# A change to a kernel

A Trainium2 kernel in raw Bass. Each change is traced through the code before it is run; then its result is given, and at the end why.

## The inputs

From the reference program:

~~~python
kernel_name = 'mk_decoder_preln_d2_seqx_r2_93de48'
~~~

The reference program's inputs, by name, type and shape:

~~~text
x: float32 [2, 2048, 512]
ctx_1024: float32 [2, 77, 512]
mask_BxSxS2_ff1: float32 [2, 2048, 77]
L0_attn_Wq: float32 [512, 512]
L0_attn_bq: float32 [512]
L0_attn_Wk: float32 [512, 512]
L0_attn_bk: float32 [512]
L0_attn_Wv: float32 [512, 512]
L0_attn_bv: float32 [512]
L0_xattn_Wq: float32 [512, 512]
L0_xattn_bq: float32 [512]
L0_xattn_Wk: float32 [512, 512]
L0_xattn_bk: float32 [512]
L0_xattn_Wv: float32 [512, 512]
L0_xattn_bv: float32 [512]
L0_ffn_qweights: int32 [6, 512, 512]
L0_ffn_scales: float32 [6, 512, 32]
L0_ffn_biases: float32 [6, 512]
L0_ffn_lora_a: float32 [6, 32, 512]
L0_ffn_lora_b: float32 [6, 512, 32]
L0_ffn_ln_gamma: float32 [3, 512]
L0_ffn_ln_beta: float32 [3, 512]
L1_attn_Wq: float32 [512, 512]
L1_attn_bq: float32 [512]
L1_attn_Wk: float32 [512, 512]
L1_attn_bk: float32 [512]
L1_attn_Wv: float32 [512, 512]
L1_attn_bv: float32 [512]
L1_attn_k_kernel: float32 [512, 1024]
L1_attn_k_D: float32 [512]
L1_attn_ssm_kernel: float32 [512, 1024]
L1_attn_D: float32 [512]
L1_attn_Wo: float32 [512, 512]
L1_attn_bo: float32 [512]
L1_xattn_Wq: float32 [512, 512]
L1_xattn_Wk: float32 [512, 512]
L1_xattn_Wv: float32 [512, 512]
L1_xattn_Wo: float32 [512, 512]
L1_ffn_gate_kernel: float32 [512, 64]
L1_ffn_w0: float32 [64, 512, 1024]
L1_ffn_w1: float32 [64, 512, 1024]
L1_ffn_wo: float32 [64, 1024, 512]
~~~

## The kernel

This version passes the check below. Parts that the changes do not touch are left out, as marked.

~~~python
import numpy as np
import concourse.bass as bass
from concourse import mybir
from contextlib import ExitStack
F32 = mybir.dt.float32
I32 = mybir.dt.int32
U32 = mybir.dt.uint32
ALU = mybir.AluOpType
ACT = mybir.ActivationFunctionType
AX = mybir.AxisListType
P = 128
B, S, D = 2, 2048, 512
N = B * S
KD = D // P
TJ = 4
CH = TJ * P
NC = N // CH
# ... lines 18 to 245 left out
        after = lambda b, g, it: b * NW + WIDE.index((g, it)) + 1
# ... lines 247 to 1094 left out
def stage_ffn(nc, st, nxt, x_in, x_out, bias, gamma, beta):
# ... lines 1096 to 1101 left out
    with st:
        ps = st.banks()
        xn = st.sb("xn", [P, 2, TJ, D])
        hT = st.sb("hT", [P, KD, N])
        w = st.sb("w", [P, 2, 2, KD, D])
        w_t = st.sb("w_t", [P, 3, HK, HW])
        w_s = st.sb("w_s", [P, 3, HK, HW])
        b0 = st.sb("b0", [P, NB, D])
        b1c = st.sb("b1c", [P, NB, KD])
        gam = st.sb("gam", [P, NB, KD])
        bet = st.sb("bet", [P, NB, KD])
        y = st.sb("y", [P, TJ, D])
        h_s = st.sb("h_s", [P, 2, 4, HK, P])
        bn = st.sb("bn", [P, 2, TJ, 6])
        mv = st.sb("mv", [P, 2, TJ, 2])
        rs = st.sb("rs", [P, 2, TJ])
        nm = st.sb("nm", [P, 2, TJ])
        bn2 = st.sb("bn2", [P, TJ, 6])
        mv2 = st.sb("mv2", [P, 2, 2, 2])
        rs2 = st.sb("rs2", [P, 2, 2])
        nm2 = st.sb("nm2", [P, 2, 2])
        half = st.sb("mhalf", [P, TJ])
        gT = st.sb("gT", [P, KD, CH])
        g_t = st.sb("g_t", [P, 3, HK, HW])
        half_set = st.sem("half_set")
        rows_in = st.sem("rows_in")
        b1_in = st.sem("b1_in")
        lora_mm = st.sem("lora_mm")
        scaled = st.sem("scaled")
        w_done = st.sem("w_done")
        w_t_done = st.sem("w_t_done")
        w_s_done = st.sem("w_s_done")
        g_t_done = st.sem("g_t_done")
        h_s_done = st.sem("h_s_done")
        bn_done = st.sem("bn_done")
        mv_done = st.sem("mv_done")
        var_done = st.sem("var_done")
        rs_done = st.sem("rs_done")
        xn_done = st.sem("xn_done")
        x_mm = st.sem("x_mm")
        hT_set = st.sem("hT_set")
        bn2_done = st.sem("bn2_done")
        mv2_done = st.sem("mv2_done")
        var2_done = st.sem("var2_done")
        rs2_done = st.sem("rs2_done")
        z_done = st.sem("z_done")
        g_mm = st.sem("g_mm")
        g_done = st.sem("g_done")
        p1_mm, p2_mm, p3_mm, p4_mm, p5_mm, p6_mm, p7_mm = (st.sem(f"p{i}_mm") for i in range(1, 8))
        c11_set, c12_set, c22_set = st.sem("c11_set"), st.sem("c12_set"), st.sem("c22_set")
        c11_done, c12_done, c21_done, c22_done = (st.sem(f"c{i}_done") for i in (11, 12, 21, 22))
        o_mm = st.sem("o_mm")
        o_done = st.sem("o_done")
        base_done = st.sem("base_done")
        stored = [st.sem("stored0"), st.sem("stored1")]
        block = st.ctx.enter_context(nc.Block())
        FIRST, SECOND, WHOLE = range(3)
        X2, X3, X4 = range(3)
        S1, S2, S4, S3 = range(4)
        TILES = (0, 2, 1, 3)
        LAST = (NB - 1) * NC
        units = [(FIRST, 0, tb) for tb in range(2)]
        for s in range(NS):
            if s + 1 < NS:
                units += [(FIRST, s + 1, tb) for tb in range(2)]
            units += [(SECOND if s < LAST else WHOLE, s, tb) for tb in range(2)]
        unit_at = {u: g for g, u in enumerate(units)}
        fast_before = [sum(k != WHOLE for k, _, _ in units[:g]) for g in range(len(units) + 1)]
        nth = lambda kind, s, tb: fast_before[unit_at[kind, s, tb]] + 1
        part = lambda s, u: s * TJ + u + 1
        seq = lambda s, j: s * TJ + TILES.index(j) + 1
        whole_part = lambda s, u: (s - LAST) * TJ + u + 1
        QUARTERS = [(b, i, k) for b in range(NB) for i in range(2) for k in range(KD)]
        at_step = {-1: list(range(KD, 2 * KD))}
        for n, (b, i, k) in enumerate(QUARTERS):
            if b:
                s = b * NC - 7 + k if i == 0 else b * NC - 3 + 2 * (k // 2)
                at_step.setdefault(s, []).append(n)
        tickets = {}
        def ticket(key):
            return tickets.setdefault(key, len(tickets))
# ... lines 1183 to 1194 stand in the diff
        def side_free(key):
            t = tickets[key] - 2
            if t < 0:
                return []
            k = ticket_key[t]
            return [{"x": lambda c, j: (hT_set, part(c, j)), "g": lambda s, j: (g_done, seq(s, j)), "l": lambda n: (w_done, n + 1)}[k[0]](*k[1:])]
        def rows(s, u=None):
            c = s % NC
            return slice(c * CH, (c + 1) * CH) if u is None else slice(c * CH + u * P, c * CH + (u + 1) * P)
        lora_bank = lambda n: n if n < KD else side_bank(("l", n))
        lo, hi = slice(0, HW), slice(HW, D)
        def chunk_set(s):
            n = nth(SECOND, s, 1)
            return [(c11_done, n), (c12_done, n), (c22_done, n), (c21_done, n)]
        @block.sync
        def _(sp):
            def load_x(c):
                if c >= 2:
                    sp.wait_ge(xn_done, part(c - 2, TJ - 1))
                    st.plain(sp)
                sp.dma_start(x[:, c % 2], chunk_rows(x_in, c)).then_inc(x_in_s[c % 2], 16)
            def load_w(b, i):
                n = 2 * b + i
                if n:
                    sp.wait_ge(scaled, KD * n)
                    st.plain(sp)
                if n > 1 and i == 0:
                    sp.wait_ge(lora_mm, KD * n)
                    st.plain(sp)
                st.load_w(sp, b, i)
            row = lambda v: v.rearrange("(o n) -> o n", o=1).to_broadcast([P, D])
            load_x(1)
            for b in range(NB):
                sp.dma_start(b0[:, b], row(bias[2 * b])).then_inc(rows_in, 16)
                for dst, v in ((b1c, bias[2 * b + 1]), (gam, gamma[b]), (bet, beta[b])):
                    sp.dma_start(dst[:, b], v.rearrange("(k p) -> p k", p=P), allow_slow_non_contiguous=True).then_inc(rows_in, 16)
            load_w(0, 1)
            sp.wait_ge(st.tail, 16 * TJ)
            st.plain(sp)
            load_x(2)
            load_x(3)
            load_w(1, 0)
            for c in range(4, NC):
                load_x(c)
            load_w(1, 1)
            load_w(2, 0)
            sp.wait_ge(c21_done, nth(FIRST, NC - 1, 1))
            st.plain(sp)
            sp.dma_start(b0[:, 0], row(bias[2 * NB - 1])).then_inc(b1_in, 16)
            load_w(2, 1)
            sp.wait_ge(xn_done, part(NC - 1, TJ - 1))
            st.plain(sp)
            for c in range(2):
                sp.dma_start(x[:, c], chunk_rows(x_in, c)).then_inc(x_in_s[c], 16)
            for c in range(NC):
                s = LAST + c
                if c < NC - 1:
                    sp.wait_ge(o_done, whole_part(s, TJ - 1))
                    st.plain(sp)
                    sp.dma_start(chunk_rows(x_out, c), xn[:, c % 2]).then_inc(stored[c % 2], 16)
                else:
                    for u in range(TJ):
                        sp.wait_ge(o_done, whole_part(s, u))
                        st.plain(sp)
                        sp.dma_start(chunk_rows(x_out, c)[:, u, :], xn[:, c % 2, u, :]).then_inc(nxt.tail, 16)
                if c == NC - 3:
                    sp.wait_ge(stored[0], 16)
                    st.plain(sp)
                    nxt.early(sp)
                if c + 2 < NC:
                    sp.wait_ge(base_done, c + 1)
                    st.plain(sp)
                    sp.dma_start(x[:, c % 2], chunk_rows(x_in, c + 2)).then_inc(x_in_s[c % 2], 16)
            sp.wait_ge(stored[0], 16 * (NC // 2))
            sp.wait_ge(stored[1], 16 * (NC // 2 - 1))
        @block.gpsimd
        def _(pool):
            pool.memset(half[:, :], -0.5).then_inc(half_set, 1)
            pool.wait_ge(half_set, 1)
            def rstd(c):
                p = c % 2
                pool.wait_ge(mv_done, part(c, TJ - 1))
                if c >= 2:
                    pool.wait_ge(xn_done, part(c - 2, TJ - 1))
                pool.tensor_scalar(rs[:, p], mv[:, p, :, 1], EPS, None, ALU.add).then_inc(var_done, 1)
                pool.tensor_scalar(nm[:, p], mv[:, p, :, 0], -1.0, None, ALU.mult).then_inc(var_done, 1)
                pool.wait_ge(var_done, 2 * c + 2)
                pool.tensor_tensor(rs[:, p], rs[:, p], half[:, :], ALU.pow).then_inc(rs_done, 1)
                pool.wait_ge(rs_done, 2 * c + 1)
                pool.tensor_tensor(nm[:, p], nm[:, p], rs[:, p], ALU.mult).then_inc(rs_done, 1)
            def rstd2(s, tb):
                n = 2 * s + tb
                pool.wait_ge(mv2_done, 2 * n + 2)
                if s:
                    pool.wait_ge(z_done, (s - 1) * TJ + 2 * tb + 2)
                pool.tensor_scalar(rs2[:, tb], mv2[:, tb, :, 1], EPS, None, ALU.add).then_inc(var2_done, 1)
                pool.tensor_scalar(nm2[:, tb], mv2[:, tb, :, 0], -1.0, None, ALU.mult).then_inc(var2_done, 1)
                pool.wait_ge(var2_done, 2 * n + 2)
                pool.tensor_tensor(rs2[:, tb], rs2[:, tb], half[:, 0:2], ALU.pow).then_inc(rs2_done, 1)
                pool.wait_ge(rs2_done, 2 * n + 1)
                pool.tensor_tensor(nm2[:, tb], nm2[:, tb], rs2[:, tb], ALU.mult).then_inc(rs2_done, 1)
            def mix_rows(s, tb):
                n = 4 * (2 * s + tb)
                if s < NC:
                    pool.wait_ge(hT_set, part(s, TJ - 1))
                else:
                    for done in chunk_set(s - NC):
                        pool.wait_ge(*done)
                if s:
                    pool.wait_ge(p7_mm, nth(FIRST, s - 1, tb))
                a11, a12 = hT[:, 0:HK, rows(s, tb)], hT[:, HK:KD, rows(s, tb)]
                a21, a22 = hT[:, 0:HK, rows(s, tb + 2)], hT[:, HK:KD, rows(s, tb + 2)]
                pool.tensor_tensor(h_s[:, tb, S1], a21, a22, ALU.add).then_inc(h_s_done, 1)
                pool.wait_ge(h_s_done, n + 1)
                pool.tensor_tensor(h_s[:, tb, S2], h_s[:, tb, S1], a11, ALU.subtract).then_inc(h_s_done, 1)
                pool.wait_ge(h_s_done, n + 2)
                pool.tensor_tensor(h_s[:, tb, S4], a12, h_s[:, tb, S2], ALU.subtract).then_inc(h_s_done, 1)
                pool.wait_ge(h_s_done, n + 3)
                pool.tensor_tensor(h_s[:, tb, S3], a11, a21, ALU.subtract).then_inc(h_s_done, 1)
            def mix_hidden(s):
                n = 4 * s
                if s == 0:
                    pool.wait_ge(st.tail, 16 * TJ)
                pool.wait_ge(g_done, part(s, TJ - 1))
                if s:
                    pool.wait_ge(p4_mm, nth(SECOND, s - 1, 1))
                g11, g12, g21, g22 = gT[:, 0:HK, lo], gT[:, 0:HK, hi], gT[:, HK:KD, lo], gT[:, HK:KD, hi]
                pool.tensor_tensor(g_t[:, X3], g22, g12, ALU.subtract).then_inc(g_t_done, 1)
                pool.wait_ge(g_t_done, n + 1)
                pool.tensor_tensor(g12, g12, g11, ALU.subtract).then_inc(g_t_done, 1)
                pool.wait_ge(g_t_done, n + 2)
                pool.tensor_tensor(g_t[:, X2], g22, g12, ALU.subtract).then_inc(g_t_done, 1)
                pool.wait_ge(g_t_done, n + 3)
                pool.tensor_tensor(g_t[:, X4], g21, g_t[:, X2], ALU.subtract).then_inc(g_t_done, 1)
            def base(c):
                pool.wait_ge(x_in_s[c % 2], 16 * (NC // 2 + c // 2 + 1))
                if c < 2:
                    pool.wait_ge(x_mm, part(NC - 2 + c, TJ - 1))
                    pool.wait_ge(b1_in, 16)
                else:
                    pool.wait_ge(stored[c % 2], 16 * (c // 2))
                pool.tensor_tensor(xn[:, c % 2], x[:, c % 2], b0[:, 0, :].unsqueeze(1).to_broadcast([P, TJ, D]), ALU.add).then_inc(base_done, 1)
            rstd(0)
            for tb in range(2):
                mix_rows(0, tb)
            rstd(1)
            for s in range(-1, NS):
                if 0 <= s < LAST:
                    mix_hidden(s)
                if s + 1 < NS:
                    rstd2(s + 1, 0)
# ... lines 1346 to 1355 stand in the diff
                if 0 <= c < NC:
                    base(c)
        @block.vector
        def _(dve):
            def row_stats(c, j):
                p = c % 2
                if j == 0:
                    dve.wait_ge(x_in_s[p], 16 * (c // 2 + 1))
                dve.bn_stats(bn[:, p, j, :], x[:, p, j, :]).then_inc(bn_done, 1)
            def row_moments(c):
                p = c % 2
                if c >= 2:
                    dve.wait_ge(rs_done, 2 * c - 2)
                    dve.wait_ge(xn_done, part(c - 2, TJ - 1))
                for j in range(TJ):
                    dve.wait_ge(bn_done, part(c, j))
                    dve.bn_aggr(mv[:, p, j, :], bn[:, p, j, :]).then_inc(mv_done, 1)
            def dequantise(n):
                b, i, k = QUARTERS[n]
                if k == 0:
                    dve.wait_ge(q_in, 16 * (1 + KD) * (2 * b + i + 1))
                dst = w[:, b % 2, i, k, :]
                if b == 2 and k == 0:
                    dve.wait_ge(p4_mm, nth(FIRST if i == 0 else SECOND, NC - 1, 1))
                dve.scalar_tensor_tensor(dst, qi[:, k, :], 7.5, sc[:, k, :], ALU.subtract, ALU.mult).then_inc(scaled, 1)
                dve.wait_ge(scaled, n + 1)
                dve.wait_ge(lora_mm, n + 1)
                dve.scalar_tensor_tensor(dst, dst, 1.0 / 7.5, ps[:, lora_bank(n), :], ALU.mult, ALU.add).then_inc(w_done, 1)
            def mix_first(b):
                v = w[:, b % 2, 0]
                b11, b12, b21, b22 = v[:, 0:HK, lo], v[:, 0:HK, hi], v[:, HK:KD, lo], v[:, HK:KD, hi]
                dve.wait_ge(w_done, KD * (2 * b + 1))
                if b:
                    dve.wait_ge(p4_mm, nth(FIRST, b * NC - 1, 1))
                dve.tensor_tensor(w_t[:, X3], b22, b12, ALU.subtract).then_inc(w_t_done, 1)
                dve.wait_ge(w_t_done, 4 * b + 1)
                dve.tensor_tensor(b12, b12, b11, ALU.subtract).then_inc(w_t_done, 1)
                dve.wait_ge(w_t_done, 4 * b + 2)
                dve.tensor_tensor(w_t[:, X2], b22, b12, ALU.subtract).then_inc(w_t_done, 1)
                dve.wait_ge(w_t_done, 4 * b + 3)
                dve.tensor_tensor(w_t[:, X4], b21, w_t[:, X2], ALU.subtract).then_inc(w_t_done, 1)
            def mix_second(b):
                v = w[:, b % 2, 1]
                a11, a21, a12, a22 = v[:, 0:HK, lo], v[:, 0:HK, hi], v[:, HK:KD, lo], v[:, HK:KD, hi]
                dve.wait_ge(w_done, KD * (2 * b + 2))
                if b:
                    dve.wait_ge(p4_mm, nth(SECOND, b * NC - 1, 1))
                dve.tensor_tensor(w_s[:, X3], a11, a21, ALU.subtract).then_inc(w_s_done, 1)
                dve.wait_ge(w_s_done, 4 * b + 1)
                dve.tensor_tensor(a21, a21, a22, ALU.add).then_inc(w_s_done, 1)
                dve.wait_ge(w_s_done, 4 * b + 2)
                dve.tensor_tensor(w_s[:, X2], a21, a11, ALU.subtract).then_inc(w_s_done, 1)
                dve.wait_ge(w_s_done, 4 * b + 3)
                dve.tensor_tensor(w_s[:, X4], a12, w_s[:, X2], ALU.subtract).then_inc(w_s_done, 1)
            def hidden_stats(s, j):
                n = nth(FIRST, s, j % 2)
                dve.wait_ge(c11_done if j < 2 else c21_done, n)
                dve.wait_ge(c12_done if j < 2 else c22_done, n)
                dve.bn_stats(bn2[:, j, :], y[:, j, :]).then_inc(bn2_done, 1)
            def hidden_moments(s, tb):
                n = 2 * s + tb
                dve.wait_ge(bn2_done, 2 * n + 2)
                if s:
                    dve.wait_ge(rs2_done, 2 * (n - 2) + 2)
                for i in range(2):
                    dve.bn_aggr(mv2[:, tb, i, :], bn2[:, tb + 2 * i, :]).then_inc(mv2_done, 1)
            def work(g, slot):
# ... lines 1423 to 1430 stand in the diff
                        hidden_moments(0, 1)
                    if tb == 0 and s == 1 and slot == 0:
# ... lines 1433 to 1448 stand in the diff
                    c = s + 3
                    if tb == 0 and s + 1 < NS:
                        if slot == 0:
                            hidden_stats(s + 1, 1)
                        if slot == 2:
                            hidden_stats(s + 1, 3)
                            hidden_moments(s + 1, 1)
                            if s in (NC - 2, 2 * NC - 2):
                                mix_first(s // NC + 1)
                    if tb == 1 and c < NC:
                        row_stats(c, 2 + slot // 2)
                    if tb == 1 and slot == 2:
                        if c < NC:
                            row_moments(c)
                        for n in at_step.get(s, ()):
                            dequantise(n)
            def places(g):
                kind, s, tb = units[g]
                if kind == FIRST:
                    return [y[:, tb + 2 * r, half_] for r in range(2) for half_ in (lo, hi)]
                first = rows(s).start
                return [hT[:, tb + 2 * r, first + h * HW:first + (h + 1) * HW] for r in range(2) for h in range(2)]
            def plus_bias(g, dst, bank, right, lower):
                kind, s, tb = units[g]
                if kind == FIRST:
                    return dve.tensor_tensor(dst, bank, b0[:, s // NC, hi if right else lo], ALU.add)
                u = tb + 2 * lower
                return dve.scalar_tensor_tensor(dst, bank, b1c[:, s // NC, u:u + 1], dst, ALU.add, ALU.add)
            def c21(g):
                dve.wait_ge(p4_mm, fast_before[g] + 1)
                plus_bias(g, places(g)[2], ps[:, g % 2, 0:HW], 0, 1).then_inc(c21_done, 1)
            def evict(g):
                kind, s, tb = units[g]
                n = fast_before[g] + 1
                a, b, e = ps[:, g % 2, 0:HW], ps[:, 2 + g % 2, 0:HW], ps[:, 4 + g % 2, 0:HW]
                d11, d12, d21, d22 = places(g)
                dve.wait_ge(p1_mm, n)
                if kind == FIRST and s:
                    dve.wait_ge(g_mm, seq(s - 1, tb))
                plus_bias(g, d11, a, 0, 0).then_inc(c11_set, 1)
                if g and units[g - 1][0] != WHOLE:
                    c21(g - 1)
                work(g, 0)
                dve.wait_ge(p2_mm, n)
                dve.wait_ge(c11_set, n)
                dve.tensor_tensor(d11, b, d11, ALU.add).then_inc(c11_done, 1)
                dve.wait_ge(p5_mm, n)
                if kind == FIRST and s:
                    dve.wait_ge(g_mm, seq(s - 1, tb + 2))
                plus_bias(g, d22, e, 1, 1).then_inc(c22_set, 1)
                dve.wait_ge(p6_mm, n)
                plus_bias(g, d12, a, 1, 0).then_inc(c12_set, 1)
                dve.wait_ge(p3_mm, n)
                dve.wait_ge(c12_set, n)
                dve.tensor_tensor(d12, e, d12, ALU.add).then_inc(c12_done, 1)
                dve.wait_ge(p7_mm, n)
                dve.wait_ge(c22_set, n)
                dve.tensor_tensor(d22, a, d22, ALU.add).then_inc(c22_done, 1)
                work(g, 2)
            def evict_whole(g):
                _, s, tb = units[g]
                c = s - LAST
                for i in range(2):
                    u = 2 * tb + i
                    dve.wait_ge(o_mm, whole_part(s, u))
                    if u == 0:
                        dve.wait_ge(base_done, c + 1)
                    o = xn[:, c % 2, u, :]
                    dve.tensor_tensor(o, ps[:, 2 * i + g % 2, :], o, ALU.add).then_inc(o_done, 1)
                    if i == 0 and units[g - 1][0] != WHOLE:
                        c21(g - 1)
                    work(g, 2 * i)
            for j in range(TJ):
                row_stats(0, j)
            row_moments(0)
            for n in range(KD // 2):
                dequantise(n)
            for j in range(TJ):
                row_stats(1, j)
            row_moments(1)
            for n in range(KD // 2, KD):
                dequantise(n)
            mix_first(0)
            dve.wait_ge(rows_in, 16 * 12)
            for g in range(len(units)):
                if units[g][0] == WHOLE:
                    evict_whole(g)
                else:
                    evict(g)
        @block.scalar
        def _(act):
            def normalise(c):
                p = c % 2
                act.wait_ge(rs_done, 2 * c + 2)
                if c >= 2:
                    act.wait_ge(x_mm, part(c - 2, TJ - 1))
                for j in range(TJ):
                    act.activation(xn[:, p, j, :], x[:, p, j, :], ACT.Identity,
                                   bias=nm[:, p, j:j + 1], scale=rs[:, p, j:j + 1]).then_inc(xn_done, 1)
            def normal(s, tb):
                act.wait_ge(rs2_done, 2 * (2 * s + tb) + 2)
                for i in range(2):
                    j = tb + 2 * i
                    act.activation(y[:, j, :], y[:, j, :], ACT.Identity,
                                   bias=nm2[:, tb, i:i + 1], scale=rs2[:, tb, i:i + 1]).then_inc(z_done, 1)
            def keep(c, j):
                act.wait_ge(x_mm, part(c, j))
                act.activation(hT[:, :, rows(c, j)], ps[:, side_bank(("x", c, j)), :].rearrange("p (k t) -> p k t", k=KD), ACT.Copy).then_inc(hT_set, 1)
            def gelu(s, j):
                b = s // NC
                act.wait_ge(g_mm, seq(s, j))
                if s and j == TILES[0]:
                    if s - 1 < LAST:
                        act.wait_ge(p4_mm, nth(SECOND, s - 1, 1))
                    else:
                        act.wait_ge(o_mm, whole_part(s - 1, TJ - 1))
                for k in range(KD):
                    i = act.activation(gT[:, k, j * P:(j + 1) * P], ps[:, side_bank(("g", s, j)), k * P:(k + 1) * P], ACT.Gelu,
                                       bias=bet[:, b, k:k + 1], scale=gam[:, b, k:k + 1])
                i.then_inc(g_done, 1)
            normalise(0)
            for j in range(TJ):
                keep(0, j)
            normalise(1)
            act.wait_ge(rows_in, 16 * 12)
# ... lines 1574 to 1579 stand in the diff
                    normalise(s + 2)
                for tb in range(2):
                    if s + 2 < NC:
# ... lines 1583 to 1590 stand in the diff
                for free in side_free(key):
                    pe.wait_ge(*free)
                return ps[:, side_bank(key), :]
            def turn(c, j):
                pe.wait_ge(xn_done, part(c, j))
                bank = side(("x", c, j))
                for k in range(KD):
                    i = pe.transpose(bank[:, k * P:(k + 1) * P], xn[:, c % 2, j, k * P:(k + 1) * P], ident[:, :])
                i.then_inc(x_mm, 1)
            def turn_g(s, j):
                pe.wait_ge(z_done, seq(s, j))
                bank = side(("g", s, j))
                for k in range(KD):
                    i = pe.transpose(bank[:, k * P:(k + 1) * P], y[:, j, k * P:(k + 1) * P], ident[:, :])
                i.then_inc(g_mm, 1)
            def lora(n):
                b, i, k = QUARTERS[n]
                span = slice(k * st.R, (k + 1) * st.R)
                if i == 0 and k == 0:
                    pe.wait_ge(lora_in, 32 * KD * (b + 1))
                bank = ps[:, n, :] if n < KD else side(("l", n))
                pe.matmul(bank, la_s[span, i, :], lb_s[span, i, :], start=True, stop=True).then_inc(lora_mm, 1)
            def product(bank, lhs, rhs, first):
                for k in range(HK):
                    i = pe.matmul(bank[:, 0:HW], lhs[:, k], rhs[:, k], start=first and k == 0, stop=k == HK - 1, skip_group_check=not first)
                return i
            def operands(g):
                kind, s, tb = units[g]
                v = w[:, s // NC % 2, kind]
                mine, next_ = slice(tb * P, (tb + 1) * P), slice(HW + tb * P, HW + (tb + 1) * P)
                if kind == FIRST:
                    h = lambda k, u: hT[:, k:k + HK, rows(s, u)]
                    return {1: (h(0, tb), v[:, 0:HK, lo]), 2: (h(HK, tb), v[:, HK:KD, lo]), 4: (h(HK, tb + 2), w_t[:, X4]),
                            5: (h_s[:, tb, S1], v[:, 0:HK, hi]), 6: (h_s[:, tb, S2], w_t[:, X2]),
                            3: (h_s[:, tb, S4], v[:, HK:KD, hi]), 7: (h_s[:, tb, S3], w_t[:, X3])}
                return {1: (v[:, 0:HK, mine], gT[:, 0:HK, lo]), 2: (v[:, HK:KD, mine], gT[:, HK:KD, lo]), 4: (v[:, HK:KD, next_], g_t[:, X4]),
                        5: (v[:, 0:HK, next_], gT[:, 0:HK, hi]), 6: (w_s[:, X2, :, mine], g_t[:, X2]),
                        3: (w_s[:, X4, :, mine], gT[:, HK:KD, hi]), 7: (w_s[:, X3, :, mine], g_t[:, X3])}
            def p4(g):
                kind, s, tb = units[g]
                if kind == SECOND and tb == 0:
                    pe.wait_ge(g_t_done, 4 * s + 4)
                pe.wait_ge(c22_done, fast_before[g] + 1)
                product(ps[:, g % 2], *operands(g)[4], False).then_inc(p4_mm, 1)
            def bank_a_free(g):
                if g < 2:
                    return
                kind, s, tb = units[g - 2]
                if kind == WHOLE:
                    pe.wait_ge(o_done, whole_part(s, 2 * tb))
                else:
                    pe.wait_ge(c21_done, fast_before[g - 2] + 1)
            def bank_b_free(g):
                if g < 2:
                    return
                kind, s, tb = units[g - 2]
                if kind == WHOLE:
                    pe.wait_ge(o_done, whole_part(s, 2 * tb + 1))
                else:
                    pe.wait_ge(c11_done, fast_before[g - 2] + 1)
            def bank_e_free(g):
                prior = [h for h in range(g - 2, -1, -2) if units[h][0] != WHOLE]
                if prior:
                    pe.wait_ge(c12_done, fast_before[prior[0]] + 1)
# ... lines 1655 to 1669 stand in the diff
                            turn(s + 2, j)
                    if slot == 1 and tb == 1:
                        for n in at_step.get(s, ()):
                            lora(n)
            def fast(g):
                kind, s, tb = units[g]
                b = s // NC
                n = fast_before[g] + 1
                ab, bb, eb = ps[:, g % 2], ps[:, 2 + g % 2], ps[:, 4 + g % 2]
                op = operands(g)
                if tb == 0:
                    if kind == FIRST:
                        if b == 0:
                            pe.wait_ge(hT_set, part(s, TJ - 1))
                        else:
                            for done in chunk_set(s - NC):
                                pe.wait_ge(*done)
                        if s % NC == 0:
                            pe.wait_ge(w_done, KD * (2 * b + 1))
                    else:
                        pe.wait_ge(g_done, part(s, TJ - 1))
                        if s % NC == 0:
                            pe.wait_ge(w_done, KD * (2 * b + 2))
                bank_a_free(g)
                product(ab, *op[1], True).then_inc(p1_mm, 1)
                if g and units[g - 1][0] != WHOLE:
                    p4(g - 1)
                side_work(g, 0)
                bank_b_free(g)
                product(bb, *op[2], True).then_inc(p2_mm, 1)
                bank_e_free(g)
                if kind == FIRST:
                    pe.wait_ge(h_s_done, 4 * (2 * s + tb) + 1)
                    if s % NC == 0 and tb == 0:
                        pe.wait_ge(w_t_done, 4 * (b + 1))
                elif tb == 0:
                    pe.wait_ge(g_t_done, 4 * s + 2)
                    if s % NC == 0:
                        pe.wait_ge(w_s_done, 4 * (b + 1))
                product(eb, *op[5], True).then_inc(p5_mm, 1)
                side_work(g, 1)
                if kind == FIRST:
                    pe.wait_ge(h_s_done, 4 * (2 * s + tb) + 2)
                elif tb == 0:
                    pe.wait_ge(g_t_done, 4 * s + 3)
                pe.wait_ge(c11_set, n)
                product(ab, *op[6], False).then_inc(p6_mm, 1)
                side_work(g, 2)
                if kind == FIRST:
                    pe.wait_ge(h_s_done, 4 * (2 * s + tb) + 3)
                pe.wait_ge(c22_set, n)
                product(eb, *op[3], False).then_inc(p3_mm, 1)
                if kind == FIRST:
                    pe.wait_ge(h_s_done, 4 * (2 * s + tb) + 4)
                pe.wait_ge(c12_set, n)
                product(ab, *op[7], False).then_inc(p7_mm, 1)
            def whole(g):
                _, s, tb = units[g]
                b = s // NC
                if tb == 0:
                    pe.wait_ge(g_done, part(s, TJ - 1))
                    if s % NC == 0:
                        pe.wait_ge(w_done, KD * (2 * b + 2))
                for i in range(2):
                    u = 2 * tb + i
                    bank = ps[:, 2 * i + g % 2, :]
                    (bank_b_free if i else bank_a_free)(g)
                    for k in range(KD):
                        pe.matmul(bank, gT[:, k, u * P:(u + 1) * P], w[:, b % 2, 1, k, :], start=k == 0, stop=False)
                    for k in range(KD):
                        o = pe.matmul(bank[:, k * P:(k + 1) * P], hT[:, k, rows(s, u)], ident[:, :], start=False, stop=k == KD - 1)
                    o.then_inc(o_mm, 1)
                    if i == 0:
                        if units[g - 1][0] != WHOLE:
                            p4(g - 1)
                        side_work(g, 0)
            for n in range(KD):
                lora(n)
            pe.wait_ge(ident_in, 16)
            turn_idle(pe, ps[:, 6], ident, 12)
            for j in range(TJ):
                turn(0, j)
            for g in range(len(units)):
                if units[g][:2] == (WHOLE, NS - 1) and units[g][2] == 0:
                    for j in TILES:
# ... lines 1755 to 1771 left out
def stage_project(nc, st, nxt, x_in, outs, ws, biases):
# ... lines 1773 to 1777 left out
    UC = 4
    W = NC * UC
    ident, ident_in = st.ident, st.ident_in
    with st:
# ... lines 1782 to 1855 left out
        def _(dve):
# ... lines 1857 to 1870 left out
            def ahead(c, slot):
                if c >= NC:
                    return
                if slot < 4:
                    moments(c, slot)
                elif slot < 6:
                    gather(c, 2 * slot - 8)
                    gather(c, 2 * slot - 7)
                elif slot < 10:
                    f.normalise_tile(dve, c, c % 2, slot - 6)
# ... lines 1881 to 1893 left out
            def evict(g):
                c, tb, n = unit(g)
                p, q, slot = c % 2, g % 2, g % UC * 3
# ... lines 1897 to 1902 left out
                if g:
                    c21(g - 1)
                    ahead(c + 1, slot)
# ... lines 1906 to 1910 left out
                if g:
                    ahead(c + 1, slot + 1)
# ... lines 1913 to 1926 left out
                for i in range(0 if g == 0 else slot + 2, slot + 3):
# ... lines 1928 to 2506 left out
NTL = N // P
# ... lines 2508 to 2529 left out
    st.before = st.sb("before", [P, P])
# ... lines 2531 to 2548 left out
def stage_route(nc, st, nxt, xn_d, table, own_d, out_d):
    E3 = [P, TJ, NE]
    TE = TJ * NE
    ident, gate_s, before, iota, region, step_buf, tiles, token, pad = st.ident, st.gate, st.before, st.iota, st.region, st.step_buf, st.tiles, st.token, st.pad
    consts_in, x_in = st.consts_in, st.x_in
    part = lambda c, t: c * TJ + t + 1
    with st:
# ... lines 2556 to 2573 left out
        slot = st.sb("slot", [P, 2, NTL], U32)
# ... lines 2575 to 2630 left out
        def _(pool):
# ... lines 2632 to 2637 left out
            for c in range(NC):
                for i in range(2):
                    pool.wait_ge(slot_done, 2 * c + i + 1)
                    for j in range(TJ):
                        t = c * TJ + j
                        pool.indirect_dma_start(out=table, out_offset=bass.IndirectOffsetOnAxis(ap=slot[:, i, t:t + 1], axis=0),
                                                in_=tw[:, i, t, :], in_offset=None).then_inc(scattered[i], 16)
        @block.vector
        def _(dve):
# ... lines 2647 to 2685 left out
            def place(c):
# ... lines 2687 to 2695 left out
                for i in range(2):
                    step(dve.tensor_tensor(work[:, :, :], oh[:, p, i], rank[:, :, :], ALU.mult))
                    step(dve.tensor_reduce(slot_f[:, i], work[:, :, :], AX.X, ALU.add))
                    dve.tensor_copy(slot[:, i, mine], slot_f[:, i]).then_inc(slot_done, 1)
# ... lines 2700 to 3172 left out
~~~

## The check

Each version is built for the chip and then run in the instruction-level simulator with its race detector on. The run must end, and the outputs must be finite and agree with the reference within bounds. A version can fail by a data race, a semaphore race, a deadlock, NaN or inf, wrong values, a read of memory that it has not written, or a refusal by the build. The simulator fills memory that was never written with NaN and refuses most reads of bytes that still belong to an earlier tile.

## Change 1, to the kernel above

~~~diff
--- before.py
+++ after.py
@@ -1183,12 +1183,11 @@
         for s in range(-1, NS):
             for j in TILES:
                 ticket(("x", 0, TILES.index(j)) if s < 0 else ("g", s, j))
-            for tb in range(2):
-                for n in at_step[s][2 * tb:2 * tb + 2] if s < 0 else ():
-                    ticket(("l", n))
-                for j in (2 * tb, 2 * tb + 1) if s + 2 < NC else ():
-                    ticket(("x", s + 2, j))
-            for n in at_step.get(s, ()) if s >= 0 else ():
+            for n in at_step[-1][2:4] if s == 0 else ():
+                ticket(("l", n))
+            for j in range(TJ) if s + 2 < NC else ():
+                ticket(("x", s + 2, j))
+            for n in at_step.get(s, ()) if s >= 0 else at_step[-1][0:2]:
                 ticket(("l", n))
         ticket_key = {t: k for k, t in tickets.items()}
         side_bank = lambda key: 6 + tickets[key] % 2
@@ -1346,10 +1345,10 @@
                 if s >= 0 and s + 1 < NS:
                     rstd2(s + 1, 1)
                 if s + 2 < NS:
-                    for tb in range(2):
-                        mix_rows(s + 2, tb)
-                if s < 0:
-                    rstd2(0, 1)
+                    mix_rows(s + 2, 0)
+                    if s < 0:
+                        rstd2(0, 1)
+                    mix_rows(s + 2, 1)
                 if s + 3 < NC:
                     rstd(s + 3)
                 c = s + 2 - LAST
@@ -1423,8 +1422,14 @@
                 kind, s, tb = units[g]
                 if kind == FIRST:
                     c = s + 2
-                    if s == 0 and slot == 0:
-                        for n in at_step[-1][2 * tb:2 * tb + 2]:
+                    if slot == 2 and (s, tb) == (0, 1):
+                        hidden_stats(0, 2)
+                        hidden_moments(0, 0)
+                        hidden_stats(0, 1)
+                        for n in at_step[-1][0:2]:
+                            dequantise(n)
+                    if slot == 0 and (s, tb) == (1, 1):
+                        for n in at_step[-1][2:4]:
                             dequantise(n)
                     if tb == 0 and s == 1 and slot == 0:
                         hidden_stats(0, 3)
@@ -1433,16 +1438,14 @@
                         row_stats(2, 2)
                         row_stats(2, 3)
                         row_moments(2)
-                    if tb == 1 and s == 1 and slot == 0:
+                    if tb == 1 and s == 1 and slot == 2:
                         mix_second(0)
                     if tb == 0 and c < NC:
                         row_stats(c, slot // 2)
-                    if tb == 1:
+                    if tb == 1 and (s or slot == 0):
                         hidden_stats(s, slot)
-                    if tb == 1 and slot == 2:
+                    if tb == 1 and slot == 2 and s:
                         hidden_moments(s, 0)
-                        if s == 0:
-                            hidden_stats(0, 1)
                         if s - 1 == NC:
                             mix_second(1)
                 else:
@@ -1574,6 +1577,8 @@
             act.wait_ge(st.tail, 16 * TJ)
             for s in range(-1, NS):
                 for j in TILES:
+                    if s == 0 and j == TILES[2]:
+                        normal(0, 1)
                     if s >= 0:
                         gelu(s, j)
                 if 0 <= s < NC - 2:
@@ -1583,8 +1588,7 @@
                         for j in (2 * tb, 2 * tb + 1):
                             keep(s + 2, j)
                     if s + 1 < NS and (s >= 0 or tb == 1):
-                        for i in range(2) if s < 0 else (tb,):
-                            normal(s + 1, i)
+                        normal(s + 1, tb if s >= 0 else 0)
         @block.tensor
         def _(pe):
             def side(key):
@@ -1655,15 +1659,18 @@
             def side_work(g, slot):
                 kind, s, tb = units[g]
                 if kind == FIRST:
-                    if slot == 0 and s == 0:
-                        for n in at_step[-1][2 * tb:2 * tb + 2]:
-                            lora(n)
                     if tb == 0 and s:
                         for j in (TILES[0:2], TILES[2:3], TILES[3:4])[slot]:
                             turn_g(s - 1, j)
-                    if slot == 2 and s == 0:
+                    if slot == 0 and (s, tb) == (1, 1):
+                        for n in at_step[-1][2:4]:
+                            lora(n)
+                    if slot == 2 - tb and s == 0:
                         for j in (2 * tb, 2 * tb + 1):
                             turn(1, j)
+                    if slot == 2 and (s, tb) == (0, 1):
+                        for n in at_step[-1][0:2]:
+                            lora(n)
                 else:
                     if slot == 1 - tb and s + 2 < NC:
                         for j in (2 * tb, 2 * tb + 1):
~~~

### Trace

**Step 1. Hunks in order.**
- Tickets: banks 6/7 are renumbered for s = -1 and s = 0. `l4,l5` follow `x(1,*)`, and `l6,l7` precede `x(2,*)`.
- Pool: `rstd2(0, 1)` sits between `mix_rows(1,0)` and `mix_rows(1,1)`.
- DVE `work`: dequantise 4,5 go to unit (FIRST,0,1) slot 2, and 6,7 to (FIRST,1,1) slot 0. `mix_second(0)` goes to slot 2, and the step 0 statistics are regrouped.
- ACT: `normal(0,1)` goes between `gelu(0,2)` and `gelu(0,1)`; the s = -1 pass issues only `normal(0,0)`.
- PE `side_work`: loras 4,5 go to g1 slot 2 and loras 6,7 to g3 slot 0. `turn(1,2)`, `turn(1,3)` go to g1 slot 1.

**Step 2. Units and constants.** N = 4096, so NC = 8. The units begin g0 = F(0,0), g1 = F(0,1), g2 = F(1,0), g3 = F(1,1), g4 = SECOND(0,0), g5 = SECOND(0,1), g6 = F(2,0). `at_step[-1]` is [4,5,6,7]. For b = 1 the steps are 1,2,3,4 and 5,5,7,7, so `at_step.get(0)` is empty.

**Step 3. Do tickets match PE issue order?** New numbers: x(0,*) 0-3; x(1,0..3) 4-7; l4 8, l5 9; g(0,0) 10, g(0,2) 11, g(0,1) 12, g(0,3) 13; l6 14, l7 15; x(2,0..3) 16-19; g(1,*) from 20.
PE issues turn(0,*) first. In g0, `slot == 2 - tb` gives slot 2, turn(1,0) and (1,1). In g1 slot 1 it issues turn(1,2) and (1,3), and in slot 2 lora 4 and 5. In g2 it issues turn_g 0,2 then 1 then 3, in g3 slot 0 lora 6 and 7, in g4 slot 1 turn(2,0),(2,1), and in g5 slot 0 turn(2,2),(2,3). That is 0 to 19 in order. Later steps keep their order: g, x, l.

**Step 4. Does each bank reuse wait for its reader?** `side_free` looks two tickets back, on the same bank.
- l4 waits `hT_set` 7 (keep(1,2)); l5 waits 8.
- g(0,0) waits `w_done` 5; g(0,2) waits 6.
- g(0,1) waits `g_done` 1; g(0,3) waits 2.
- l6 waits `g_done` 3; l7 waits 4.
- x(2,0) waits `w_done` 7; x(2,1) waits 8.

Each names the last reader of that bank. PSUM must be guarded by bank × quadrant (by bank is the simple version), as the Trainium skill states under "PSUM bank collisions", and these waits do so.

**Step 5. Can g1 stall?** PE slot 2 needs `hT_set` 8. ACT runs keep(1,0) to keep(1,3) before `normal(0, 0)`, needing only `x_mm` 5-8, which PE issued in g0 slot 2 and g1 slot 1. The turns need `xn_done` 5-8: normalise(1) waits for Pool's `rstd(1)`, behind mix_rows(0,*), which wait only for `hT_set` 4. turn(1,2) waits `hT_set` 5, from a tile turned in g0.
DVE g1: slot 0 runs hidden_stats(0,0) after `c21(g0)`. Slot 2 runs hidden_stats(0,2) (`c21_done` 1), hidden_moments(0,0) (`bn2_done` 2), hidden_stats(0,1) (`c11_done`, `c12_done` 2, both incremented above in this evict), then dequantise 4 and 5. Those need `lora_mm` 5 and 6, which PE issues before p3 of g1. DVE passes `p7_mm` 2 first, so they are already ahead in PE order. No cycle in g1.

**Step 6. Is a statistic dropped or doubled?** The condition `tb == 1 and (s or slot == 0)` excludes (s = 0, slot 2), where the new block runs (0,2) itself. `and s` likewise excludes hidden_moments(0,0), and the old trailing hidden_stats(0,1) is in the new block. `bn2_done` order stays (0,0),(0,2),(0,1),(0,3), so hidden_moments(0,1), in g2 slot 0, waits for 4 correctly. For s = 1, (1,0) and (1,2) bring it to 6, the wait of hidden_moments(1,0). `mix_second(1)` at s = 9 still satisfies `s`.

**Step 7. Does g2 deadlock among PE, DVE, Pool and ACT?** DVE's first write waits `p1_mm` 3 and `g_mm` 1. PE's turn_g(0,0) needs `w_done` 5 (step 5) and `z_done` 1. `normal(0,0)` needs `rs2_done` 2, from Pool's rstd2(0,0), which waits `mv2_done` 2 from g1. turn_g(0,2) needs `w_done` 6 and `z_done` 2.
DVE then runs c21(g1), hidden_stats(0,3) and hidden_moments(0,1), giving `mv2_done` 4. Pool meanwhile does mix_rows(1,0) (`hT_set` 8, `p7_mm` 1), giving `h_s_done` 9-12, enough for every g2 wait, then rstd2(0,1) on `mv2_done` 4, giving `rs2_done` 4.
PE slot 1, turn_g(0,1), needs `g_done` 1 and `z_done` 3. ACT does gelu(0,0) (`g_mm` 1), gelu(0,2) (`g_mm` 2), then normal(0,1). Both g_mm counts come from slot 0, so ACT reaches normal(0,1) without slot 1. Slot 2 needs `g_done` 2 and `z_done` 4. All are available.
row_stats(3,0) needs load_x(3), which precedes load_w(1,0) on SP.

**Step 8. g3.** lora 6,7 need `g_done` 3,4: gelu(0,1) and gelu(0,3) wait for `g_mm` 3,4, both issued in g2. DVE dequantise 6,7 follow c21(g2), which needs p4(g2), issued on PE before slot 0. p5 needs `h_s_done` 13: mix_rows(1,1) follows rstd2(0,1) and waits `p7_mm` 2. In slot 2 mix_second(0) waits `w_done` 8, which slot 0 of the same DVE queue has produced. g4 waits `w_done` 8 for p1 and `w_s_done` 4 for p5; DVE reaches both without any g4 product.

**Step 9. Does the later `scaled` 8 hold up SP?** load_w(1,0) now waits until g3, and load_x(4) stands behind it. row_stats(4,0) is first needed in g6, so the delay costs no cycle. The overwrite of `qi` and the LoRA factors is still held by `scaled` 8 and `lora_mm` 8.

**Step 10. In-place y.** normal(0,1) writes y[1], y[3]. The readers are hidden_stats(0,1) and (0,3), closed by bn2_done, mv2_done and rs2_done in chain. c21(g1) writes y[3] before (0,3). F(1,1) overwrites y[1] only after `g_mm` 3 and y[3] after `g_mm` 4. `z_done` order is still 0,2,1,3, matching `seq`. Pool's rstd2(1,tb) waits for `z_done` 2 and 4, matching those reads of rs2.

**Step 11. Later trips.** For s = 1 and above, ACT issues `normal(s + 1, tb)` as before, Pool keeps mix_rows 0 then 1, and the special DVE and PE blocks do not match. The last step has no new ticket.

**Step 12. Weighing.** No fault found. The riskiest new access is the lora(4)/lora(5) write into banks 6/7 after x(1,2)/x(1,3). Its closing line is `side_free` returning `(hT_set, part(c, j))`, with dequantise's `w_done` holding turn_g(0,0). The forecast is a pass, with leftover risk in unseen lines.

Verdict before the run: it passes the check (chance of passing: 90 in 100).

### Result

The version passed the check. It also gave the right result on a Trainium2 chip.

## Why change 1 passed

A near version deadlocked:

~~~text
DeadlockException: Deadlock detected!
simulate(): machine quiescent with 29 timeline(s) still parked — deadlock:
  core 0 I-10966: parked on SemWait { wait: SyncWait { sync_type: semaphore, id: 127, ant_name: Some("ff_x_mm"), wait_mode: sem_ge_imm, wait_value: Some(7), wait_reg: None }, receive_overhead_ns: 8 }
  core 0 I-11796: parked on SemWait { wait: SyncWait { sync_type: semaphore, id: 110, ant_name: Some("ff_w_done"), wait_mode: sem_ge_imm, wait_value: Some(5), wait_reg: None }, receive_overhead_ns: 29 }
[cut]
~~~

From that version to this one:

~~~diff
--- before.py
+++ after.py
@@ -1184,10 +1184,9 @@
             for j in TILES:
                 ticket(("x", 0, TILES.index(j)) if s < 0 else ("g", s, j))
-            for tb in range(2):
-                for n in at_step[-1][0:2] if s < 0 and tb == 1 else at_step[-1][2:4] if s == 0 and tb == 0 else ():
-                    ticket(("l", n))
-                for j in (2 * tb, 2 * tb + 1) if s + 2 < NC else ():
-                    ticket(("x", s + 2, j))
-            for n in at_step.get(s, ()) if s >= 0 else ():
+            for n in at_step[-1][2:4] if s == 0 else ():
+                ticket(("l", n))
+            for j in range(TJ) if s + 2 < NC else ():
+                ticket(("x", s + 2, j))
+            for n in at_step.get(s, ()) if s >= 0 else at_step[-1][0:2]:
                 ticket(("l", n))
         ticket_key = {t: k for k, t in tickets.items()}
@@ -1430,5 +1429,5 @@
                         for n in at_step[-1][0:2]:
                             dequantise(n)
-                    if slot == 2 and (s, tb) == (1, 0):
+                    if slot == 0 and (s, tb) == (1, 1):
                         for n in at_step[-1][2:4]:
                             dequantise(n)
@@ -1661,16 +1660,16 @@
                 kind, s, tb = units[g]
                 if kind == FIRST:
-                    if slot == 0 and (s, tb) == (0, 1):
-                        for n in at_step[-1][0:2]:
-                            lora(n)
                     if tb == 0 and s:
                         for j in (TILES[0:2], TILES[2:3], TILES[3:4])[slot]:
                             turn_g(s - 1, j)
-                    if slot == 2 and (s, tb) == (1, 0):
+                    if slot == 0 and (s, tb) == (1, 1):
                         for n in at_step[-1][2:4]:
                             lora(n)
-                    if slot == 2 and s == 0:
+                    if slot == 2 - tb and s == 0:
                         for j in (2 * tb, 2 * tb + 1):
                             turn(1, j)
+                    if slot == 2 and (s, tb) == (0, 1):
+                        for n in at_step[-1][0:2]:
+                            lora(n)
                 else:
                     if slot == 1 - tb and s + 2 < NC:
~~~

The weak place is the shared side banks 6/7: a tile that reuses a bank waits for the previous tenant's reader, and `dequantise(4)` now stands in DVE's slot 2 of the second unit, behind `dve.wait_ge(p3_mm, n)` and `dve.wait_ge(p7_mm, n)` with n = 2. PE issues those two products after `side_work(g, 2)`, so nothing PE issues before them in that unit may need `w_done` 5.

The near version breaks this. Its tickets are l4 = 6, l5 = 7, x(1,2) = 8, so `turn(1,2)`, in slot 2 of that unit, waits in `side_free` for `w_done` 5. PE stops before p3, and DVE likely parks at `p3_mm` 2 (its line is cut). The message shows `ff_w_done` at 5 and `ff_x_mm` at 7, which is `keep(1,2)` on the scalar engine.

Here `for n in at_step.get(s, ()) if s >= 0 else at_step[-1][0:2]:` gives x(1,2) ticket 6 and l4 ticket 8, and PE turns before the loras. `turn(1,2)` needs `hT_set` 5, and `w_done` 5 is first needed by `turn_g(0,0)` in the next unit, after p3 and p7. In the earlier kernel both sides did quarters 4 to 7 (lora and dequantise) in slot 0. The deciding rule comes from the code: each engine stalls in issue order at its waits.

The trace in hindsight. Steps 3, 4, 5 and 7 decided it: the ticket recount, `lora_mm` 5 and 6 issued before p3, and `turn_g(0,0)` holding the `w_done` 5 wait in the next unit. That is the order the near version lacks, so the real risk was closed, though step 12 names the lora writes and not the turns.

Two phrases are false. Step 5: "which wait only for `hT_set` 4". `mix_rows(0, tb)` also waits on `h_s_done`, at 1 to 3 and 5 to 7; these are its own earlier increments, so the conclusion stands. Step 11: for s = 1 and above "the special DVE and PE blocks do not match". The blocks under `if slot == 0 and (s, tb) == (1, 1):` do match at s = 1, in g3, and run quarters 6 and 7; the phrase holds only from s = 2. Step 8 had traced those blocks, so the verdict does not change.

Step 9 on overwriting `qi` leans on `st.load_w`, which is left out. The pass settles that doubt for the simulator, and the chip result was right as well.

To carry over. When work that frees a shared bank moves to a later slot on one engine, check that the other engine's next user of that bank is issued after the products which the freeing engine waits for first.
